# A change to a kernel

A Trainium2 kernel in raw Bass. Each change is traced through the code before it is run; then its result is given, and at the end why.

## The inputs

From the reference program:

~~~python
kernel_name = 'mk_early_fusion_d1_tok_img256_r4_fdeaf4'
~~~

The reference program's inputs, by name, type and shape:

~~~text
x: float32 [8, 64, 128, 64]
txt: float32 [8, 32, 64]
L0_tok_W: float32 [64, 1152]
L0_attn_w_qkv: float32 [192, 64]
L0_attn_w_proj: float32 [64, 64]
L0_attn_b_proj: float32 [64]
L0_ffn_gate_w: float32 [64, 8]
L0_ffn_gate_b: float32 [8]
L0_ffn_W1: float32 [8, 64, 128]
L0_ffn_b1: float32 [8, 128]
L0_ffn_W2: float32 [8, 128, 64]
L0_ffn_b2: float32 [8, 64]
~~~

## The kernel

This version passes the check below. Parts that the changes do not touch are left out, as marked.

~~~python
from contextlib import ExitStack
import concourse.bass as bass
from concourse import mybir
F32 = mybir.dt.float32
BF16 = mybir.dt.bfloat16
I32 = mybir.dt.int32
ALU = mybir.AluOpType
ACT = mybir.ActivationFunctionType
AX = mybir.AxisListType
P = 128
B, C, T, V = 8, 64, 128, 64
TXT = 32
D = 64
PATCH, STRIDE = 16, 8
NPATCH = T // STRIDE
NFREQ = PATCH // 2 + 1
IMG = V * NPATCH
L = IMG + TXT
H, DH = 4, 16
E, HID = 8, 128
PAIRS = B // 2
CH = L // 3
NCH = 3
QTP = IMG // P + 1
LP = QTP * P
KT = IMG // P
HALF = IMG // 2
SCALE = float(DH) ** -0.5
EPS = 1e-5
ROWS = 6 * DH
UNITS = NCH * (1 + KT * H)
GROUPS = NCH * KT
QT = H * KT
MAXU = 2 * QT + 2 + NCH
PARTS = [(0, 0), (0, 1), (1, 0), (0, 2), (1, 1), (2, 0)]
C_ID, C_CENTRE, C_MEAN, C_DEN, C_FOLD, C_DFT, C_ORDER, C_TAIL = 0, 128, 256, 384, 512, 576, 592, 600
C_COLS = 632
AT_VALUES = [0, 3]
AT_RECIP = 5
AT_FINISH = [15, 18, 21, 24, 27, 30]
AT_EMBED = [list(range(32, 47, 2)), list(range(48, 63, 2))]
AT_TOKENISE = [AT_EMBED[0][-1], AT_EMBED[1][-1], 65, 67, 69, 71, 74, 77, 79, 81]
FIRST_MAX = 14
AT_SHIFT = FIRST_MAX + 71
AT_PROJECT = {"odd": [34, 37, 40], "even": [88, 91, 94]}
EARLY_PROJECT = [4, 7, 10]
EARLY_VALUES = [13, 16]
EARLY_EMBED = [list(range(20, 35, 2)), list(range(36, 51, 2))]
EARLY_TOKENISE = [EARLY_EMBED[0][-1], EARLY_EMBED[1][-1], 51, 52, 54, 56, 58, 61, 63, 65]
PV_LAG = 2 * H
N_SETUP = 11
SHIFT_DMAS = 3
N_FFN = 8
PRESETS = 21
USES = {"tokenise": 10, "project": 3, "values": 2, "shift": 1, "finish": 6}
def build(nc, x, txt, tok_w, w_qkv, w_proj, b_proj, gate_w, gate_b, w1, b1, w2, b2, consts, out):
    with ExitStack() as ctx:
        def sb(name, shape, dt=F32):
            return ctx.enter_context(nc.sbuf_tensor(name, shape, dt))
        def bank(name):
            return ctx.enter_context(nc.psum_tensor(name, [P, 512], F32))
        def sem(name):
            return ctx.enter_context(nc.semaphore(name))
        cw_dram = nc.dram_tensor("gates_by_expert", [E, B * L], F32, kind="Internal").ap()
# ... lines 65 to 75 left out
        projT = sb("projT", [P, D])
        proj_bias = sb("proj_bias", [P, 1])
        gate_sb = sb("gate_sb", [P, E])
        gate_bias = sb("gate_bias", [P, E])
        w1_sb = sb("w1_sb", [P, E, HID])
        w01, w10, w20 = [sb(name, [P, E, HID], BF16) for name in ("w01", "w10", "w20")]
        w2_sb = sb("w2_sb", [P, E, D])
        biases = sb("biases", [P, E + E // 2])
        b1_sb, b2_sb = biases[:, 0:E], biases[:, E:E + E // 2]
        bias_in = sb("bias_in", [E + E // 2, P])
        tok_m = sb("tok_m", [P, 8, D])
        h2_all = sb("h2_all", [P, PAIRS, L])
        xc = sb("xc", [P, L])
        sq = sb("sq", [P, L])
        xn = sb("xn", [P, L])
        roots = sb("roots", [P, 2 * KT + 2])
        root_work = sb("root_work", [P, 2, 2 * KT + 2])
        qk_part = x_part = [sb(f"part{i}", [P, L], BF16) for i in range(3)]
        x_rest = sq
        TILES = 2 * KT + 2
        gate_pair = sb("gate_pair", [P, 2, E])
        logits = sb("logits", [P, TILES, E])
        gate_e = sb("gate_e", [P, TILES, E])
        rest = sb("rest", [P, TILES, E])
        hit = sb("hit", [P, TILES, E])
# ... lines 101 to 104 left out
        cw_tail = sb("cw_tail", [2 * E, TXT])
        banks = [bank(f"bank{i}") for i in range(8)]
        score_bank = banks[0:3]
        o_bank = banks[3]
        max_bank = banks[4:7]
        side_bank = banks[7]
        setup_loaded = sem("setup_loaded")
        ffn_loaded = sem("ffn_loaded")
# ... lines 113 to 121 left out
        h_stored = sem("h_stored")
# ... lines 123 to 134 left out
        exp_done = sem("exp_done")
        pv_done = sem("pv_done")
        o_ready = sem("o_ready")
        o_free = sem("o_free")
        den_moved = sem("den_moved")
        recip_done = sem("recip_done")
        recip_moved = sem("recip_moved")
        on_ready = sem("on_ready")
        norm_full = sem("norm_full")
        norm_read = sem("norm_read")
        x_part0 = sem("x_part0")
        x_split = sem("x_split")
        x_stacked = sem("x_stacked")
        gate_step = sem("gate_step")
        gate_exp = sem("gate_exp")
        cw_stored = sem("cw_stored")
        cw_loaded = [sem("cw_loaded0"), sem("cw_loaded1")]
        h2_loaded = [sem("h2_loaded0"), sem("h2_loaded1")]
        hid_full = sem("hid_full")
        gelu_done = sem("gelu_done")
        y_full = sem("y_full")
        y_read = sem("y_read")
        summed = sem("summed")
        out_full = sem("out_full")
        out_read = sem("out_read")
        out_stored = sem("out_stored")
        zeroed = sem("zeroed")
        phase1 = ExitStack()
        def sb1(name, shape, dt=F32):
            return phase1.enter_context(nc.sbuf_tensor(name, shape, dt))
        xt = [sb1(f"x{i}", [P, NPATCH + 1, 4, V]) for i in range(2)]
        text_in = sb1("text_in", [TXT, 2, D])
        h_new = sb1("h_new", [P, L])
        h_res = sb1("h_res", [P, L])
        qk_rest = sb1("qk_rest", [P, L])
        qs = [sb1(f"q_stack{i}", [P, H, LP], BF16) for i in range(2)]
        ks = [sb1(f"k_stack{i}", [P, H, LP], BF16) for i in range(2)]
        v_tiles = [sb1(f"v_tiles{i}", [P, KT, H, 32]) for i in range(2)]
        v_tail = [sb1(f"v_tail{i}", [P, P]) for i in range(2)]
        max_parts = sb1("max_parts", [P, QT, 3])
        max_tail = sb1("max_tail", [P, NCH])
        negm = sb1("negm", [P, 2, P])
        m_part = sb1("m_part", [H * QTP, 3, P], BF16)
        m_rest = sb1("m_rest", [H * QTP, P])
        probs = sb1("probs", [P, 3, H, CH])
        tok_in = probs[0:2 * NFREQ, :, :, :].rearrange("r i h l -> r (i h l)")[:, 0:D * C]\
            .rearrange("r (d c) -> r d c", c=C)
        probs_tail = [sb1(f"probs_tail{i}", [P, CH]) for i in range(NCH)]
        ot = [sb1(f"heads_out{i}", [P, L]) for i in range(2)]
        den = sb1("den", [P, H * L // P])
        recip_rows = sb1("recip_rows", [P, L])
        recip = sb1("recip", [P, L])
        on = sb1("on", [P, L])
        g_values0 = USES["tokenise"] + USES["project"]
        g_project1 = g_values0 + USES["values"]
        g_values1 = g_project1 + USES["project"]
        g_tokenise1 = g_values1 + USES["values"]
        g_shift0 = g_tokenise1 + USES["tokenise"]
        g_slot0 = g_shift0 + 1
        per_slot = USES["values"] + USES["finish"] + USES["shift"] + USES["project"]
        g_slot1 = g_slot0 + USES["shift"] + USES["project"]
        per_round = 2 * per_slot + USES["tokenise"]
        def slot_plan(odd, q):
            return (2 * q + 1, g_slot1 + per_round * q) if odd else (2 * q + 2, g_slot1 + per_slot + per_round * q)
        def side_steps(u, stages, b, par, q, g):
            ahead = q + 1 if par else q + 2
            order = []
            if u == 0:
                for i in range(2):
                    if "maxima" in stages:
                        order.append(("stack", i, b + 1, 1 - par, q + 1, g))
                    if "finish" in stages:
                        order.append(("spread", i, b - 1, 1 - par, q, g))
            if u == AT_RECIP and "finish" in stages:
                order.append(("recip", 0, b - 1, 1 - par, q, g))
            if u == 0 and "load" in stages:
                order.append(("load", 0, None, None, q + 2, g))
            for stage, at, t, tpar, pair in (("values", AT_VALUES, b + 1, 1 - par, q + 1),
                                             ("finish", AT_FINISH, b - 1, 1 - par, q),
                                             ("tokenise", AT_TOKENISE, None, None, q + 2),
                                             ("project", AT_PROJECT["odd"] if par else [], b + 2, par, ahead),
                                             ("shift", [AT_SHIFT], b + 1, 1 - par, q + 1),
                                             ("project", [] if par else AT_PROJECT["even"], b + 2, par, ahead)):
                if stage in stages:
                    if u in at:
                        order.append((stage, at.index(u), t, tpar, pair, g))
                    if stage == "tokenise":
                        for i in range(2):
                            if u in AT_EMBED[i][:-1]:
                                order.append(("embed", (i, AT_EMBED[i].index(u)), None, None, pair, g))
                    if at:
                        g = g + USES[stage]
            if "maxima" in stages and FIRST_MAX <= u < FIRST_MAX + MAXU:
                order.append(("maxima", u - FIRST_MAX, b + 1, 1 - par, q + 1, g))
            return order
        FIRST_NORM = {10: [("centre", 0)], 12: [("centre", 1)], 14: [("centre", 2)], 18: [("roots", 0)],
# ... lines 231 to 234 left out
        NEXT = ("values", "maxima", "shift")
        BESIDE = {0: ("maxima", "shift", "project"), "odd": NEXT + ("load", "project", "finish"),
                  "even": NEXT + ("project", "finish", "tokenise"), 5: NEXT + ("project", "finish"),
                  6: NEXT + ("finish",), 7: ("finish",)}
        def run_phase1(eng, attend_unit, side, after_slot, norm_step=None):
            def slot(b, par, q, g, stages):
                for u in range(UNITS):
                    attend_unit(b, par, u, g)
                    for step in side_steps(u, stages, b, par, q, g):
                        side(*step)
                    if isinstance(b, int) and b == B - 1 and norm_step:
                        for name, i in FIRST_NORM.get(u, []):
                            norm_step(eng, name, i, 0)
                after_slot(b, par)
            for i in range(USES["tokenise"]):
                for j in range(7 if i < 2 else 0):
                    side("embed", (i, j), None, None, 0, 0)
                side("tokenise", i, None, None, 0, 0)
            for i in range(USES["project"]):
                side("project", i, 0, 0, 0, USES["tokenise"])
            for i in range(2):
                side("stack", i, 0, 0, 0, 0)
            for i in range(USES["values"]):
                side("values", i, 0, 0, 0, g_values0)
            for u in range(MAXU):
                side("maxima", u, 0, 0, 0, g_project1)
                if u in EARLY_PROJECT:
                    side("project", EARLY_PROJECT.index(u), 1, 1, 0, g_project1)
                if u in EARLY_VALUES:
                    side("values", EARLY_VALUES.index(u), 1, 1, 0, g_values1)
                for i, at in enumerate(EARLY_TOKENISE):
                    if i < 2 and u in EARLY_EMBED[i][:-1]:
                        side("embed", (i, EARLY_EMBED[i].index(u)), None, None, 1, g_tokenise1)
                    if u == at:
                        side("tokenise", i, None, None, 1, g_tokenise1)
            side("shift", 0, 0, 0, 0, g_shift0)
            slot(0, 0, -1, g_slot0, BESIDE[0])
            with eng.Fori(0, 2) as q:
                b, g = slot_plan(True, q)
                slot(b, 1, q, g, BESIDE["odd"])
                b, g = slot_plan(False, q)
                slot(b, 0, q, g, BESIDE["even"])
            b, g = slot_plan(True, 2)
            slot(b, 1, 2, g, BESIDE[5])
            slot(6, 0, 2, g + per_slot, BESIDE[6])
            g7 = g + 2 * per_slot - USES["project"]
            slot(7, 1, 3, g7, BESIDE[7])
            for stage, i in (("spread", 0), ("recip", 0), ("spread", 1)):
                side(stage, i, 7, 1, 3, g7)
            for i in range(USES["finish"]):
                side("finish", i, 7, 1, 3, g7 + USES["finish"])
        def at_least(eng, s, value):
            if not isinstance(value, int) or value > 0:
                eng.wait_ge(s, value)
        def in_prologue(g):
            return isinstance(g, int) and g < g_values0
        def step_bank(i, g):
            return banks[(g + i) % 8] if in_prologue(g) else side_bank
        def all_free(i, g):
            return in_prologue(g) and g + i in (1, 2, 4, 5, 8, 9, 11, 12)
        def full(eng, i, g):
            eng.wait_ge(side_full, g + i + 1)
            return step_bank(i, g)
        def freed(eng, i, g):
            at_least(eng, side_free, g + i + 1)
        X_DMAS = 9
        ROOT_STEPS = 12
        chunk = [slice(c * CH, (c + 1) * CH) for c in range(NCH)]
        NORM_TILES = [slice(P * t, min(P * t + P, L)) for t in range(KT + 1)]
        WIDE = 3 * P
        wide = [slice(WIDE * i, min(WIDE * i + WIDE, L)) for i in range(NCH)]
        def token_variances(bank, squares):
            for t, tokens in enumerate(NORM_TILES):
                rows = slice(0, tokens.stop - tokens.start)
                last = nc.tensor.matmul(bank[rows, 2 * t:2 * t + 2], squares[:, tokens], mean[:, 0:P:D],
                                        start=True, stop=True)
            return last
        def inverse_roots(dve, y, work, bank, done, n):
            v, t = work[:, 0, :], work[:, 1, :]
            base = ROOT_STEPS * n
            full, tail = slice(0, 2 * KT), slice(2 * KT, 2 * KT + 2)
            nc.vector.tensor_scalar(v[:, full], bank[:, full], EPS, None, ALU.add).then_inc(done, 1)
            nc.vector.tensor_scalar(v[0:TXT, tail], bank[0:TXT, tail], EPS, None, ALU.add).then_inc(done, 1)
# ... lines 318 to 322 left out
            for newton in range(3):
# ... lines 324 to 331 left out
                    last.then_inc(done, 1)
                step += 3
            return last
        def spread_roots(bank, roots, i):
            for t in range(3 * i, 3 * i + 3):
                tokens = NORM_TILES[t]
                n = tokens.stop - tokens.start
                for bp in range(2):
                    last = nc.tensor.matmul(bank[D * bp:D * bp + D, tokens.start - WIDE * i:tokens.stop - WIDE * i],
                                            roots[0:n, 2 * t + bp:2 * t + bp + 1].broadcast_to([n, D]),
                                            ident[0:n, 0:n], start=True, stop=True)
            return last
        X_STACKS = 8
        KPB = NCH * E
        YPB = KPB // 2
        NORM_FILLS = 2 * NCH + 3
        ROOTS, GATES, TURN = NCH, 2 * NCH + 1, 2 * NCH + 2
        CHOICE = 17
        order = cst[:, C_ORDER:C_ORDER + E]
        def norm_bank(p, fill):
            return banks[4 + fill % 3] if isinstance(p, int) and p == 0 else banks[7]
        def over_slots(ap):
            return ap.unsqueeze(1).broadcast_to([P, TILES, E])
        def over_experts(ap):
            return ap.broadcast_to([P, TILES, E])
        def norm_scalar(act, name, i, p):
            if name == "centre":
                if i == 0:
                    at_least(act, x_split, 3 * p)
                act.wait_ge(norm_full, NORM_FILLS * p + i + 1)
                src = norm_bank(p, i)[:, 0:CH]
                nc.scalar.activation(xc[:, chunk[i]], src, ACT.Copy)
                nc.scalar.activation(sq[:, chunk[i]], src, ACT.Square).then_inc(norm_read, 1)
            elif name == "gates":
                act.wait_ge(norm_read, NORM_FILLS * p + GATES)
                at_least(act, x_stacked, 16 * X_STACKS * p)
                nc.scalar.activation(x_part[0][:, :], xn[:, :], ACT.Copy).then_inc(x_part0, 1)
            elif (name, i) == ("choose", 1):
                act.wait_ge(gate_step, CHOICE * p + 2)
                nc.scalar.activation(gate_e[:, :, :], gate_e[:, :, :], ACT.Exp).then_inc(gate_exp, 1)
        v = nc.vector
        lg = logits[:, :, :]
        CHOOSE = [
            lambda: v.tensor_reduce(top[:, :, :], lg, AX.X, ALU.max),
            lambda: v.tensor_tensor(gate_e[:, :, :], lg, over_experts(top[:, :, :]), ALU.subtract),
            lambda: v.tensor_tensor(hit[:, :, :], lg, over_experts(top[:, :, :]), ALU.is_equal),
            lambda: v.tensor_tensor(hit[:, :, :], hit[:, :, :], over_slots(order), ALU.mult),
            lambda: v.tensor_reduce(top[:, :, :], hit[:, :, :], AX.X, ALU.max),
# ... lines 380 to 393 left out
        def norm_vector(dve, name, i, p):
            if name == "centre" and isinstance(p, int) and p == 0:
                if i == 0:
# ... lines 397 to 400 left out
                    for bp in range(2):
                        rows = slice(D * bp, D * bp + D)
                        v.tensor_copy(gate_pair[rows, bp, :], gate_sb[rows, :]).then_inc(zeroed, 1)
            elif name == "roots":
                dve.wait_ge(norm_full, NORM_FILLS * p + ROOTS + 1)
# ... lines 406 to 432 left out
            elif name == "split":
# ... lines 434 to 436 left out
                elif i == 1:
                    dve.wait_ge(x_split, 3 * p + 1)
                    ins = v.tensor_copy(x_part[1][:, :], x_rest[:, :])
                else:
                    dve.wait_ge(x_split, 3 * p + 2)
                    ins = v.tensor_tensor(x_part[2][:, :], x_rest[:, :], x_part[1][:, :], ALU.subtract)
                ins.then_inc(x_split, 1)
            elif name == "turn":
                dve.wait_ge(norm_full, NORM_FILLS * p + TURN + 1)
                at_least(dve, cw_stored, 16 * 3 * p)
                bank = norm_bank(p, TURN)
                v.tensor_copy(cw_t[:, :], bank[:, 0:P])
                v.tensor_copy(cw_tail[:, :], bank[0:2 * E, P:P + TXT]).then_inc(norm_read, 1)
        def norm_tensor(pe, name, i, p):
            fill = {"centre": i, "roots": ROOTS, "scale": ROOTS + 1 + i, "gates": GATES, "turn": TURN}.get(name)
            if fill is None:
                return
            bank = norm_bank(p, fill)
            if not (isinstance(p, int) and p == 0 and name in ("centre", "scale") and i > 0):
                at_least(pe, norm_read, NORM_FILLS * p + fill)
            if name == "centre":
                if i == 0:
                    if isinstance(p, int) and p == 0:
                        pe.wait_ge(h_stored, 16)
                    at_least(pe, out_read, 2 * p - 3)
                last = nc.tensor.matmul(bank[:, 0:CH], centre,
                                        h2_all[:, bass.ds(p, 1), chunk[i]].rearrange("p o l -> p (o l)"),
                                        start=True, stop=True)
            elif name == "roots":
                last = token_variances(bank, sq)
            elif name == "scale":
                last = spread_roots(bank, roots, i)
            elif name == "gates":
                pe.wait_ge(zeroed, 4)
                at_least(pe, out_read, 2 * p - 2)
                for t in range(KT):
                    nc.tensor.matmul(bank[:, 2 * E * t:2 * E * t + 2 * E], xn[:, P * t:P * t + P],
                                     gate_pair[:, :, :].rearrange("p b e -> p (b e)"), start=True, stop=True)
                last = nc.tensor.matmul(bank[0:TXT, P:P + 2 * E], xn[:, IMG:L],
                                        gate_pair[:, :, :].rearrange("p b e -> p (b e)"), start=True, stop=True)
            else:
                pe.wait_ge(gate_step, CHOICE * (p + 1))
                nc.tensor.transpose(bank[:, 0:P], hit[:, 0:2 * KT, :].rearrange("p t e -> p (t e)"), ident)
# ... lines 480 to 483 left out
        def store_gates(sp, p):
            sp.wait_ge(norm_read, NORM_FILLS * (p + 1))
            for bp in range(2):
                first = L * (2 * p + bp)
                sp.dma_start(cw_dram[:, first:first + IMG].rearrange("e (t j) -> t e j", t=KT),
                             cw_t[D * bp:D * bp + D, :]).then_inc(cw_stored, 16)
            sp.dma_start(cw_dram.rearrange("e (b l) -> b e l", b=B)[2 * p:2 * p + 2, :, IMG:L], cw_tail[:, :])\
              .then_inc(cw_stored, 16)
            sp.wait_ge(cw_stored, 16 * 3 * (p + 1))
        with nc.Block() as block:
            @block.sync
            def _(sp):
                def load_x(pair):
                    for bp in range(2):
                        src = x[bass.ds(2 * pair + bp, 1)].rearrange("o c t v -> (o c) t v")
                        for th in range(2):
                            part = slice(C * th, C * th + C)
                            sp.dma_start(xt[bp][part, 0:NPATCH, :, :],
                                         src.rearrange("c (j h t) v -> h c j t v", h=2, t=4)[th])\
                              .then_inc(x_loaded, 16)
                            sp.dma_start(xt[bp][part, NPATCH, :, :],
                                         src[:, T - 1:T, :].broadcast_to([C, 4, V])).then_inc(x_loaded, 16)
                    sp.dma_start(text_in[:, :, :], txt[bass.ds(2 * pair, 2)].rearrange("b t d -> t b d"))\
                      .then_inc(x_loaded, 16)
# ... lines 508 to 514 left out
                for half in range(2):
                    sp.dma_start(v_in[:, half, :], w_qkv[2 * D:3 * D, :]).then_inc(setup_loaded, 16)
                sp.dma_start(bias_in[0:E, :], b1).then_inc(setup_loaded, 16)
                sp.dma_start(bias_in[E:E + E // 2, :], b2.rearrange("(k o) n -> k (o n)", o=2))\
# ... lines 519 to 522 left out
                for half in range(2):
                    rows = slice(D * half, D * half + D)
                    sp.dma_start(proj_bias[rows, :], b_proj.rearrange("(n o) -> n o", o=1)).then_inc(ffn_loaded, 16)
                    sp.dma_start(gate_sb[rows, :], gate_w).then_inc(ffn_loaded, 16)
                    sp.dma_start(w1_sb[rows, :, :], w1.rearrange("e c n -> c e n")).then_inc(ffn_loaded, 16)
                sp.dma_start(gate_bias[:, :], gate_b.rearrange("(o e) -> o e", o=1).broadcast_to([P, E]))\
                  .then_inc(ffn_loaded, 16)
                sp.dma_start(w2_sb[:, :, :], w2.rearrange("e n c -> n e c")).then_inc(ffn_loaded, 16)
                def stack_parts(par, products):
                    for n in products:
                        a, k = PARTS[n]
                        rows = slice(DH * n, DH * n + DH)
                        sp.dma_start(qs[par][rows, :, 0:L], qk_part[a][0:D, :]).then_inc(stacked, 16)
                        sp.dma_start(ks[par][rows, :, 0:L], qk_part[k][D:P, :]).then_inc(stacked, 16)
                def attend_unit(b, par, u, g):
                    pass
                def side(stage, i, t, par, pair, g):
                    if (stage, i) == ("spread", 0):
                        sp.wait_ge(o_free, NCH * (t + 1))
                        sp.dma_start(den[:, :], ot[par][DH:P:32, :]).then_inc(den_moved, 16)
                    elif stage == "spread":
                        sp.wait_ge(recip_done, t + 1)
                        sp.dma_start(recip_rows[DH:P:32, :], den[:, :]).then_inc(recip_moved, 16)
                    elif (stage, i) == ("stack", 0):
                        attended, split = UNITS * (t - 1), NCH * (t + 1)
                        at_least(sp, scores_ready, attended)
                        sp.wait_ge(part1_done, split)
                        sp.wait_ge(part2_done, split)
                        sp.wait_ge(part3_done, split)
                        stack_parts(par, range(3))
                    elif stage == "stack":
                        stack_parts(par, range(3, 6))
                    elif stage == "shift":
                        sp.wait_ge(shift_step, 3 * (t + 1))
                        for n in range(3):
                            row = slice(ROWS + n, ROWS + n + 1)
                            sp.dma_start(qs[par][row, :, :], m_part[:, n, :]).then_inc(shifted, 16)
                    elif stage == "load":
                        sp.wait_ge(side_free, g)
                        load_x(pair)
                    elif stage == "tokenise" and isinstance(pair, int) and pair == 0 and i == 2:
                        sp.wait_ge(side_full, 3)
                        load_x(1)
                    elif stage == "tokenise" and isinstance(pair, int) and pair == 0 and i == 3:
                        freed(sp, 2, g)
                        sp.dma_start(h_res[:, :], h_new[:, :]).then_inc(h_copied, 16)
                    elif stage == "finish" and i == 5 and par == 1:
                        freed(sp, 5, g)
                        sp.dma_start(h2_all[:, bass.ds(pair, 1), :].rearrange("p o l -> p (o l)"), h_res[:, :])\
                          .then_inc(h_stored, 16)
                        sp.wait_ge(h_stored, 16 * (pair + 1))
                        if not (isinstance(t, int) and t == B - 1):
                            sp.dma_start(h_res[:, :], h_new[:, :]).then_inc(h_copied, 16)
                run_phase1(nc.sync, attend_unit, side, lambda b, par: None,
                           lambda eng, name, i, p: store_gates(sp, p) if name == "turn" else None)
                sp.wait_ge(ffn_loaded, 16 * N_FFN)
            @block.gpsimd
            def _(pool):
                def side(stage, i, t, par, pair, g):
                    if stage == "project":
                        pool.wait_ge(part2_done, NCH * t + i + 1)
                        at_least(pool, stacked, 16 * 12 * t)
                        nc.gpsimd.tensor_tensor(qk_part[2][:, chunk[i]], qk_rest[:, chunk[i]], qk_part[1][:, chunk[i]],
                                                ALU.subtract).then_inc(part3_done, 1)
                    elif stage == "finish" and i % 2 == 0:
                        freed(pool, i, g)
                        c = i // 2
                        nc.gpsimd.tensor_tensor(on[:, chunk[c]], ot[par][:, chunk[c]], recip[:, chunk[c]], ALU.mult)\
                          .then_inc(on_ready, 1)
                run_phase1(nc.gpsimd, lambda b, par, u, g: None, side, lambda b, par: None)
            @block.scalar
            def _(act):
                act.wait_ge(setup_psum, 1)
                nc.scalar.activation(qkT[:, :], banks[0][:, 0:P], ACT.Copy)
                act.wait_ge(preset, 2)
                for i in range(2):
                    rows = slice(D * i, D * i + D)
                    nc.scalar.activation(vT[rows, i, :], banks[0][rows, P:P + D], ACT.Copy)
                nc.scalar.activation(biases[:, :], banks[0][:, 2 * P:2 * P + E + E // 2], ACT.Copy)
                nc.scalar.activation(projT[:, :], banks[0][:, P + D:P + 2 * D], ACT.Copy).then_inc(setup_done, 1)
                def evacuate_o(b, par, qc):
                    act.wait_ge(o_ready, NCH * b + qc + 1)
                    nc.scalar.activation(ot[par][:, chunk[qc]], o_bank[:, 0:CH], ACT.Copy).then_inc(o_free, 1)
                def attend_unit(b, par, u, g):
                    qc, r = divmod(u, 1 + KT * H)
                    act.wait_ge(scores_ready, UNITS * b + u + 1)
                    src = score_bank[u % 3][:, 0:CH]
                    if r == 0:
                        nc.scalar.activation(probs_tail[qc][:, :], src, ACT.Exp, scale=SCALE).then_inc(exp_done, 1)
                        return
                    kt, h = divmod(r - 1, H)
                    group = KT * qc + kt
                    if h == 0:
                        at_least(act, pv_done, GROUPS * b + group - 2)
                    nc.scalar.activation(probs[:, group % 3, h, :], src, ACT.Exp, scale=SCALE).then_inc(exp_done, 1)
                    if r == 6 and qc > 0:
                        evacuate_o(b, par, qc - 1)
                def side(stage, i, t, par, pair, g):
                    if stage == "project":
                        bank = full(act, i, g)
                        at_least(act, stacked, 16 * 12 * t)
                        nc.scalar.activation(qk_part[0][:, chunk[i]], bank[:, 0:CH], ACT.Copy).then_inc(part1_done, 1)
                    elif stage == "values":
                        bank = full(act, i, g)
                        if i == 0:
                            nc.scalar.activation(v_tiles[par][:, :, :, 0:DH].rearrange("p k h d -> p (k h) d"),
                                                 bank[:, :].rearrange("p (k d) -> p k d", d=DH), ACT.Copy)\
                              .then_inc(side_free, 1)
                        else:
                            for h in range(H):
                                rows = slice(32 * h, 32 * h + 32)
                                last = nc.scalar.activation(v_tail[par][rows, 32 * h:32 * h + DH], bank[rows, 0:DH], ACT.Copy)
                            last.then_inc(side_free, 1)
                    elif stage == "tokenise" and i in (0, 2):
                        bank = full(act, i, g)
                        at_least(act, h_copied, 16 * pair)
                        cols, n = (slice(0, HALF), HALF) if i == 0 else (slice(IMG, L), TXT)
                        nc.scalar.activation(h_new[:, cols], bank[:, 0:n], ACT.Copy).then_inc(side_free, 1)
                    elif stage == "tokenise" and 3 <= i < 6:
                        c = i - 3
                        bank = full(act, i, g)
                        nc.scalar.activation(xc[:, chunk[c]], bank[:, 0:CH], ACT.Copy)
                        nc.scalar.activation(sq[:, chunk[c]], bank[:, 0:CH], ACT.Square).then_inc(side_free, 1)
                    elif stage == "finish" and i % 2 == 0:
                        bank = full(act, i, g)
                        nc.scalar.activation(recip[:, chunk[i // 2]], bank[:, 0:CH], ACT.Copy).then_inc(side_free, 1)
                run_phase1(nc.scalar, attend_unit, side, lambda b, par: evacuate_o(b, par, NCH - 1), norm_scalar)
            @block.vector
            def _(dve):
# ... lines 652 to 667 left out
                nc.vector.tensor_copy(tok_m[:, :, :].rearrange("p k d -> p d k"),
                                      banks[1][:, :].rearrange("p (d k) -> p d k", k=8)).then_inc(setup_done, 1)
                def side(stage, i, t, par, pair, g):
                    if stage == "recip":
                        dve.wait_ge(den_moved, 16 * (t + 1))
# ... lines 673 to 724 left out
                    elif stage == "tokenise" and i == 6:
                        inverse_roots(dve, roots[:, :], root_work, full(dve, i, g), roots_step, pair).then_inc(side_free, 1)
                    elif stage == "tokenise" and i > 6:
                        bank, tokens = full(dve, i, g), wide[i - 7]
                        nc.vector.tensor_tensor(xn[:, tokens], xc[:, tokens], bank[:, 0:tokens.stop - tokens.start],
                                                ALU.mult).then_inc(side_free, 1)
                    elif stage == "finish":
                        c = i // 2
                        if i % 2 == 1:
                            bank = full(dve, i, g)
                            rows = slice(D * par, D * par + D)
                            dve.wait_ge(h_copied, 16 * (pair + 1))
                            dve.wait_ge(ffn_loaded, 16 * N_FFN)
                            nc.vector.scalar_tensor_tensor(out=h_res[rows, chunk[c]], in0=bank[rows, 0:CH],
# ... lines 739 to 760 left out
            def _(pe):
# ... lines 762 to 791 left out
                def attend_unit(b, par, u, g):
# ... lines 793 to 807 left out
                    if chunk_of >= 0 and step % H == 0 and step < H * KT:
                        heads_times_v(b, par, KT * chunk_of + step // H, g)
                def embed(bank, half, part):
                    next_block, t4 = divmod(part, 4)
                    first = NPATCH // 2 * half + next_block
                    for bp in range(2):
                        last = nc.tensor.matmul(bank[D * bp:D * bp + D, :], tok_m[:, part, :],
                                                xt[bp][:, first:first + NPATCH // 2, t4, :],
                                                start=(part == 0), stop=(part == 7), skip_group_check=True)
                    return last
                def side(stage, i, t, par, pair, g):
                    rows = None if par is None else slice(D * par, D * par + D)
                    if stage == "maxima":
# ... lines 821 to 842 left out
                    if stage == "embed":
                        half, part = i
                        if part == 0:
                            if half == 0:
                                pe.wait_ge(x_loaded, 16 * X_DMAS * (pair + 1))
                            if not all_free(half, g):
                                freed(pe, half - 1, g)
# ... lines 850 to 898 left out
        x01 = sb("x01", [P, B, L], BF16)
        x02 = sb("x02", [P, B, L], BF16)
# ... lines 901 to 907 left out
        AT_NORM = {0: [("centre", 0)], 1: [("centre", 1)], 2: [("centre", 2)],
# ... lines 909 to 912 left out
        FOLD_LAST, FOLD_FIRST = 8, 20
        def run_phase2(eng, product, norm_step, fold_batch, step_first=False):
            def pair(n):
                ends = isinstance(n, int) and n == PAIRS - 1
                for m in range(2 * YPB):
                    bp, place = divmod(m, YPB)
                    c, k = divmod(place, 4)
                    if not step_first:
                        product(2 * n + bp, bp, c, k, n)
                    for name, i in [] if ends else AT_NORM.get(m, []):
                        norm_step(eng, name, i, n + 1)
                    if step_first:
                        product(2 * n + bp, bp, c, k, n)
                    if m == FOLD_LAST and not (isinstance(n, int) and n == 0):
                        fold_batch(2 * n - 1, 1, NORM_FILLS * (n + 1) + (0 if ends else GATES))
                    if m == FOLD_FIRST:
                        fold_batch(2 * n, 0, NORM_FILLS * (n + 1) + (0 if ends else NORM_FILLS))
            pair(0)
            with eng.Fori(1, PAIRS - 1) as n:
                pair(n)
            pair(PAIRS - 1)
        with nc.Block() as block:
            @block.sync
            def _(sp):
                def stack(p):
                    sp.wait_ge(x_split, 3 * p + 3)
                    for bp in range(2):
                        rows = slice(D * bp, D * bp + D)
                        for half, to, part in ((0, x01, 0), (1, x01, 1), (0, x02, 0), (1, x02, 2)):
                            sp.dma_start(to[D * half:D * half + D, 2 * p + bp, :], x_part[part][rows, :])\
                              .then_inc(x_stacked, 16)
                def load_gates(b):
                    at_least(sp, y_read, YPB * (b - 1))
                    for o in range(2):
                        src = cw_dram.rearrange("(k o) (b l) -> o b k l", o=2, b=B)[o, b]
                        sp.dma_start(cwb[b % 2][D * o:D * o + D, :, :],
                                     src.unsqueeze(0).broadcast_to([D, E // 2, L])).then_inc(cw_loaded[b % 2], 16)
                def load_h2(b):
                    rows = slice(D * (b % 2), D * (b % 2) + D)
                    sp.dma_start(h2[b % 2][:, :], h2_all[rows, b // 2, :]).then_inc(h2_loaded[b % 2], 16)
                def store(b):
                    sp.wait_ge(out_read, b + 1)
                    rows = out[b, 0:IMG, :].rearrange("(v t o) c -> o v t c", t=KT, o=2)
                    for o in range(2):
                        sp.dma_start(rows[o], outs[b % 2][V * o:V * o + V, :, :]).then_inc(out_stored, 16)
                    sp.dma_start(out[b, IMG:L, :], out_tail[b % 2][:, :]).then_inc(out_stored, 16)
                    sp.wait_ge(out_stored, 16 * 3 * (b + 1))
                    if b + 2 < B:
                        load_h2(b + 2)
                for b in range(2):
                    load_h2(b)
                stack(0)
                load_gates(0)
                for n in range(PAIRS):
                    load_gates(2 * n + 1)
                    if n > 0:
                        store(2 * n - 1)
                    if n + 1 < PAIRS:
                        stack(n + 1)
                        store_gates(sp, n + 1)
                        load_gates(2 * n + 2)
                    store(2 * n)
                store(B - 1)
            @block.gpsimd
            def _(pool):
                def product(b, bp, c, k, n):
                    if k == 0:
                        return
                    dst = acc[:, bp, chunk[c]]
                    first = YPB * b + 4 * c
                    if (c, k) == (0, 1):
                        at_least(pool, out_full, b - 1)
                    at_least(pool, summed, first + k - 1)
                    pool.wait_ge(y_read, first + k + 1)
                    nc.gpsimd.tensor_tensor(dst, prod[:, 0, :] if k == 1 else dst, prod[:, k, :], ALU.add)\
                      .then_inc(summed, 1)
                    if k == 3:
                        if c == 0:
                            pool.wait_ge(h2_loaded[bp], 16 * (n + 1))
                        pool.wait_ge(summed, first + 3)
                        nc.gpsimd.tensor_tensor(acc[0:D, bp, chunk[c]], acc[0:D, bp, chunk[c]], h2[bp][:, chunk[c]],
                                                ALU.add).then_inc(summed, 1)
                run_phase2(nc.gpsimd, product, lambda eng, name, i, p: None, lambda b, bp, fills: None, step_first=True)
            @block.scalar
            def _(act):
                def product(b, bp, c, k, n):
                    for e in (2 * k, 2 * k + 1):
                        act.wait_ge(hid_full, KPB * b + E * c + e + 1)
                        at_least(act, y_full, YPB * b + (E * c + e) // 2 - 1)
                        nc.scalar.activation(hid[:, e % 4, :], banks[e % 4][:, 0:CH], ACT.Gelu,
                                             bias=b1_sb[:, e:e + 1]).then_inc(gelu_done, 1)
                def evacuate_out(b, bp, fills):
                    act.wait_ge(out_full, b + 1)
                    nc.scalar.activation(outs[bp][:, :, :].rearrange("p t c -> p (t c)"), banks[6][:, :], ACT.Copy)
                    nc.scalar.activation(out_tail[bp][:, :], banks[7][0:TXT, 0:D], ACT.Copy).then_inc(out_read, 1)
                run_phase2(nc.scalar, product, norm_scalar, evacuate_out)
                evacuate_out(B - 1, 1, 0)
            @block.vector
            def _(dve):
                def product(b, bp, c, k, n):
                    if (c, k) == (0, 0):
                        dve.wait_ge(cw_loaded[bp], 16 * 2 * (n + 1))
                    dve.wait_ge(y_full, YPB * b + 4 * c + k + 1)
                    at_least(dve, summed, YPB * b + 4 * (c - 1) + max(k, 1))
                    nc.vector.scalar_tensor_tensor(out=prod[:, k, :], in0=banks[4 + k % 2][:, 0:CH], scalar=b2_sb[:, k:k + 1],
                                           in1=cwb[bp][:, k, chunk[c]], op0=ALU.add, op1=ALU.mult).then_inc(y_read, 1)
                run_phase2(nc.vector, product, norm_vector, lambda b, bp, fills: None, step_first=True)
            @block.tensor
            def _(pe):
                def experts_out(b, bp, c, k):
                    pe.wait_ge(gelu_done, KPB * b + E * c + 2 * k + 2)
                    at_least(pe, y_read, YPB * b + 4 * c + k - 1)
                    for o in range(2):
                        e = 2 * k + o
                        last = nc.tensor.matmul(banks[4 + k % 2][D * o:D * o + D, 0:CH], w2_sb[:, e, :],
                                                hid[:, e % 4, :], start=True, stop=True)
                    last.then_inc(y_full, 1)
                def product(b, bp, c, k, n):
                    if (bp, c, k) == (0, 0, 0):
                        pe.wait_ge(x_stacked, 16 * X_STACKS * (n + 1))
                        if isinstance(n, int) and n == 0:
                            pe.wait_ge(w_split, 7)
                    for e in (2 * k, 2 * k + 1):
                        at_least(pe, gelu_done, KPB * b + E * c + e - 3)
                        for i, (w, xs) in enumerate(((w01, x01), (w10, x01), (w20, x02))):
                            last = nc.tensor.matmul(banks[e % 4][:, 0:CH], w[:, e, :],
                                                    xs[:, bass.ds(b, 1), chunk[c]].rearrange("p o l -> p (o l)"),
                                                    start=(i == 0), stop=(i == 2))
                        last.then_inc(hid_full, 1)
                    if k > 0:
                        experts_out(b, bp, c, k - 1)
                    elif c > 0:
                        experts_out(b, bp, c - 1, 3)
                    elif bp > 0 or not (isinstance(n, int) and n == 0):
                        experts_out(b - 1, 1 - bp, NCH - 1, 3)
                def fold_batch(b, bp, fills):
                    pe.wait_ge(norm_read, fills)
                    at_least(pe, out_read, b)
                    pe.wait_ge(summed, YPB * (b + 1))
                    for t in range(KT):
                        nc.tensor.matmul(banks[6][:, D * t:D * t + D], acc[:, bp, P * t:P * t + P], fold,
                                         start=True, stop=True)
                    nc.tensor.matmul(banks[7][0:TXT, 0:D], acc[:, bp, IMG:L], fold, start=True, stop=True)\
                      .then_inc(out_full, 1)
                run_phase2(nc.tensor, product, norm_tensor, fold_batch)
                experts_out(B - 1, 1, NCH - 1, 3)
                fold_batch(B - 1, 1, NORM_FILLS * PAIRS)
# ... lines 1060 to 1076 left out
_INS = ["x", "txt", "L0_tok_W", "L0_attn_w_qkv", "L0_attn_w_proj", "L0_attn_b_proj", "L0_ffn_gate_w",
        "L0_ffn_gate_b", "L0_ffn_W1", "L0_ffn_b1", "L0_ffn_W2", "L0_ffn_b2"]
def kernel(**inputs):
    import numpy as np
    import concourse.bacc as bacc
    from concourse.bass_utils import run_bass_kernel_spmd
    nc = bacc.Bacc("TRN2", target_bir_lowering=False, num_devices=1)
    arrays = {f"in_{name}": np.ascontiguousarray(inputs[name]) for name in _INS}
    arrays["in_constants"] = constants()
    args = [nc.dram_tensor(n, a.shape, mybir.dt.from_np(a.dtype), kind="ExternalInput").ap() for n, a in arrays.items()]
    out = nc.dram_tensor("out_0", (B, L, D), F32, kind="ExternalOutput").ap()
    build(nc, *args, out)
    return run_bass_kernel_spmd(nc, [arrays], core_ids=[0]).results[0]["out_0"]
~~~

## The check

Each version is built for the chip and then run in the instruction-level simulator with its race detector on. The run must end, and the outputs must be finite and agree with the reference within bounds. A version can fail by a data race, a semaphore race, a deadlock, NaN or inf, wrong values, a read of memory that it has not written, or a refusal by the build. The simulator fills memory that was never written with NaN and refuses most reads of bytes that still belong to an earlier tile.

## Change 1, to the kernel above

~~~diff
--- before.py
+++ after.py
@@ -85,6 +85,7 @@
         bias_in = sb("bias_in", [E + E // 2, P])
         tok_m = sb("tok_m", [P, 8, D])
         h2_all = sb("h2_all", [P, PAIRS, L])
+        h_res = sb("h_res", [P, L])
         xc = sb("xc", [P, L])
         sq = sb("sq", [P, L])
         xn = sb("xn", [P, L])
@@ -144,7 +145,7 @@
         norm_read = sem("norm_read")
         x_part0 = sem("x_part0")
         x_split = sem("x_split")
-        x_stacked = sem("x_stacked")
+        x_stacked = [sem("x_stacked0"), sem("x_stacked1")]
         gate_step = sem("gate_step")
         gate_exp = sem("gate_exp")
         cw_stored = sem("cw_stored")
@@ -165,7 +166,6 @@
         xt = [sb1(f"x{i}", [P, NPATCH + 1, 4, V]) for i in range(2)]
         text_in = sb1("text_in", [TXT, 2, D])
         h_new = sb1("h_new", [P, L])
-        h_res = sb1("h_res", [P, L])
         qk_rest = sb1("qk_rest", [P, L])
         qs = [sb1(f"q_stack{i}", [P, H, LP], BF16) for i in range(2)]
         ks = [sb1(f"k_stack{i}", [P, H, LP], BF16) for i in range(2)]
@@ -194,6 +194,7 @@
         per_slot = USES["values"] + USES["finish"] + USES["shift"] + USES["project"]
         g_slot1 = g_slot0 + USES["shift"] + USES["project"]
         per_round = 2 * per_slot + USES["tokenise"]
+        g_epilogue = g_slot1 + 2 * per_round + 2 * per_slot - USES["project"] + USES["finish"]
         def slot_plan(odd, q):
             return (2 * q + 1, g_slot1 + per_round * q) if odd else (2 * q + 2, g_slot1 + per_slot + per_round * q)
         def side_steps(u, stages, b, par, q, g):
@@ -282,16 +283,19 @@
             for stage, i in (("spread", 0), ("recip", 0), ("spread", 1)):
                 side(stage, i, 7, 1, 3, g7)
             for i in range(USES["finish"]):
-                side("finish", i, 7, 1, 3, g7 + USES["finish"])
+                side("finish", i, 7, 1, 3, g_epilogue)
+            assert g_epilogue == g7 + USES["finish"]
         def at_least(eng, s, value):
             if not isinstance(value, int) or value > 0:
                 eng.wait_ge(s, value)
         def in_prologue(g):
             return isinstance(g, int) and g < g_values0
+        def in_epilogue(g):
+            return isinstance(g, int) and g == g_epilogue
         def step_bank(i, g):
-            return banks[(g + i) % 8] if in_prologue(g) else side_bank
+            return banks[(g + i) % 8] if in_prologue(g) else banks[i] if in_epilogue(g) else side_bank
         def all_free(i, g):
-            return in_prologue(g) and g + i in (1, 2, 4, 5, 8, 9, 11, 12)
+            return in_prologue(g) and g + i in (1, 2, 4, 5, 8, 9, 11, 12) or in_epilogue(g) and i in (2, 4)
         def full(eng, i, g):
             eng.wait_ge(side_full, g + i + 1)
             return step_bank(i, g)
@@ -341,7 +345,7 @@
                                             roots[0:n, 2 * t + bp:2 * t + bp + 1].broadcast_to([n, D]),
                                             ident[0:n, 0:n], start=True, stop=True)
             return last
-        X_STACKS = 8
+        X_STACKS = 4
         KPB = NCH * E
         YPB = KPB // 2
         NORM_FILLS = 2 * NCH + 3
@@ -364,7 +368,8 @@
                 nc.scalar.activation(sq[:, chunk[i]], src, ACT.Square).then_inc(norm_read, 1)
             elif name == "gates":
                 act.wait_ge(norm_read, NORM_FILLS * p + GATES)
-                at_least(act, x_stacked, 16 * X_STACKS * p)
+                for stacks in x_stacked:
+                    at_least(act, stacks, 16 * X_STACKS * p)
                 nc.scalar.activation(x_part[0][:, :], xn[:, :], ACT.Copy).then_inc(x_part0, 1)
             elif (name, i) == ("choose", 1):
                 act.wait_ge(gate_step, CHOICE * p + 2)
@@ -456,8 +461,7 @@
                 at_least(pe, norm_read, NORM_FILLS * p + fill)
             if name == "centre":
                 if i == 0:
-                    if isinstance(p, int) and p == 0:
-                        pe.wait_ge(h_stored, 16)
+                    pe.wait_ge(h_stored, 16 * (p + 1))
                     at_least(pe, out_read, 2 * p - 3)
                 last = nc.tensor.matmul(bank[:, 0:CH], centre,
                                         h2_all[:, bass.ds(p, 1), chunk[i]].rearrange("p o l -> p (o l)"),
@@ -570,8 +574,8 @@
                         freed(sp, 5, g)
                         sp.dma_start(h2_all[:, bass.ds(pair, 1), :].rearrange("p o l -> p (o l)"), h_res[:, :])\
                           .then_inc(h_stored, 16)
-                        sp.wait_ge(h_stored, 16 * (pair + 1))
                         if not (isinstance(t, int) and t == B - 1):
+                            sp.wait_ge(h_stored, 16 * (pair + 1))
                             sp.dma_start(h_res[:, :], h_new[:, :]).then_inc(h_copied, 16)
                 run_phase1(nc.sync, attend_unit, side, lambda b, par: None,
                            lambda eng, name, i, p: store_gates(sp, p) if name == "turn" else None)
@@ -934,13 +938,12 @@
         with nc.Block() as block:
             @block.sync
             def _(sp):
-                def stack(p):
-                    sp.wait_ge(x_split, 3 * p + 3)
-                    for bp in range(2):
-                        rows = slice(D * bp, D * bp + D)
-                        for half, to, part in ((0, x01, 0), (1, x01, 1), (0, x02, 0), (1, x02, 2)):
-                            sp.dma_start(to[D * half:D * half + D, 2 * p + bp, :], x_part[part][rows, :])\
-                              .then_inc(x_stacked, 16)
+                def stack(b):
+                    sp.wait_ge(x_split, 3 * (b // 2) + 3)
+                    rows = slice(D * (b % 2), D * (b % 2) + D)
+                    for half, to, part in ((0, x01, 0), (1, x01, 1), (0, x02, 0), (1, x02, 2)):
+                        sp.dma_start(to[D * half:D * half + D, b, :], x_part[part][rows, :])\
+                          .then_inc(x_stacked[b % 2], 16)
                 def load_gates(b):
                     at_least(sp, y_read, YPB * (b - 1))
                     for o in range(2):
@@ -959,16 +962,18 @@
                     sp.wait_ge(out_stored, 16 * 3 * (b + 1))
                     if b + 2 < B:
                         load_h2(b + 2)
+                stack(0)
+                load_gates(0)
+                stack(1)
                 for b in range(2):
                     load_h2(b)
-                stack(0)
-                load_gates(0)
                 for n in range(PAIRS):
                     load_gates(2 * n + 1)
                     if n > 0:
                         store(2 * n - 1)
                     if n + 1 < PAIRS:
-                        stack(n + 1)
+                        stack(2 * n + 2)
+                        stack(2 * n + 3)
                         store_gates(sp, n + 1)
                         load_gates(2 * n + 2)
                     store(2 * n)
@@ -1028,9 +1033,9 @@
                                                 hid[:, e % 4, :], start=True, stop=True)
                     last.then_inc(y_full, 1)
                 def product(b, bp, c, k, n):
-                    if (bp, c, k) == (0, 0, 0):
-                        pe.wait_ge(x_stacked, 16 * X_STACKS * (n + 1))
-                        if isinstance(n, int) and n == 0:
+                    if (c, k) == (0, 0):
+                        pe.wait_ge(x_stacked[bp], 16 * X_STACKS * (n + 1))
+                        if isinstance(b, int) and b == 0:
                             pe.wait_ge(w_split, 7)
                     for e in (2 * k, 2 * k + 1):
                         at_least(pe, gelu_done, KPB * b + E * c + e - 3)
~~~

### Trace

1. The diff in order.
- `h_res` [P, L] F32 moves from `sb1` to `sb`.
- `x_stacked` becomes two semaphores.
- `g_epilogue` is added, and the last six `finish` steps pass it, with an assert.
- `in_epilogue` is added. `step_bank` gives `banks[i]` there, and `all_free` is true for i 2 and 4.
- `X_STACKS` goes from 8 to 4, and ACT `gates` waits on both semaphores.
- PE `centre` waits `h_stored` 16*(p+1) for every p.
- SP drops the `h_stored` wait after the last store.
- `stack` works per batch, and the SP order at the phase 2 start changes.
- PE `product` waits `x_stacked[bp]` at (c,k)==(0,0). The `w_split` wait moves to b == 0.

Left out in part are PE `side`, `norm_vector`, `FIRST_NORM`, `AT_NORM`, `attend_unit` and some phase 2 buffers. None of these is guessed at.

2. Space. L = 1056, so `h_res` is 4224 bytes. The phase 1 total is unchanged by the move. Phase 2 grows by 4224 bytes. Its visible large buffers, `x01` and `x02`, take 33792 bytes together, against more than 130000 bytes of `sb1` buffers that were released: `xt` 34816, the stacks 36864, `probs` 16896 and others. The full phase 2 total cannot be formed, but nothing points near the limit.

3. Does g_epilogue equal the real counter? USES gives per_slot = 2+6+1+3 = 12. The tail has g = g_slot1 + 2*per_round, and g7 = g + 24 - 3. g_epilogue is g_slot1 + 2*per_round + 24 - 3 + 6 = g7 + 6, so the assert holds. Could another step carry that int? Slot 6 starts at g+12 = g7-9, with values at g7-9, finish at g7-7 and shift at g7-1. Slot 7 finish carries g7. Loop values of g are not ints. Only the epilogue matches.

4. Are banks 0 to 3 idle when PE writes them? Slot 7's last units are 96, 97 and 98, in banks 0, 1 and 2, all read by ACT `Exp`. Then `after_slot` runs `evacuate_o(7, par, 2)`, which reads bank 3 and increments `o_free` to 24. ACT is strict FIFO, so that completion follows the Exp reads. SP `spread` 0 waits `o_free` >= NCH*8 = 24, then moves `den`. DVE waits `den_moved` 128 and gives `recip_done`. SP waits `recip_done` 8 and fills `recip_rows`, incrementing `recip_moved`. PE's step 0 consumes `recip_rows`. Its wait line is left out and untouched by the diff. A bank written after that data arrives is written after all four were read.

5. Are banks 4 and 5 idle? The p = 0 norm fills use `banks[4 + fill % 3]`. Bank 4 takes fills 0, 3, 6; bank 5 takes 1, 4, 7; bank 6 takes 2, 5, 8. PE waits `norm_read` >= 8 before `turn` (fill 8) in slot 7. By then all eight fills 0..7 have been read, so banks 4 and 5 are free. The unread turn is in bank 6, which i = 0..5 never names. The maxima stop with slot 6, before the norm fills use these banks.

6. What of skipping the free wait at i = 2 and 4? Can ACT's free of step 2 stand in for DVE's free of step 1?
- The increments are: 0 ACT, 1 DVE, 2 ACT, 3 DVE, 4 ACT, 5 DVE.
- Pool i=0 waits g+1. Step 1 needs `on_ready` from Pool i=0, and step 2 follows step 1 on PE. Only step 0 can meet that wait.
- Pool i=2 and PE i=3 wait g+3. Step 3 needs Pool's second `on_ready`, so 0, 1 and 2 must all have freed.
- Pool i=4 and PE i=5 wait g+5. Step 5 needs Pool's third product, so 0..4 are all in.
- SP `freed(5)` waits g+6, which is everything.

No wait accepts a substitute. The order of 1 against 2 is open, but both are needed for g+3.

7. Data under the overlap. Step 2 writes `recip` chunk 1 while step 1 uses `on` chunk 0 and `h_res` chunk 0. The chunks and banks differ (2 against 1). Steps 3 and 4 use banks 3 and 4, again apart. ACT and DVE both take the bank from `full`, which uses `step_bank`, so readers follow the new mapping. PE's own selection is left out. At i = 0 `all_free` is false, so the epilogue still follows slot 7's last use of bank 7.

8. The removed `h_stored` wait. The last store (t = 7, pair 3) reads `h_res` after side_free reached g_epilogue+6. It may be in flight into phase 2. Its source is now persistent and has no later writer. Its destination is `h2_all` pair 3. Who reads that?
- PE `centre` p=3 waits 64. It runs in pair(2).
- `load_h2(6)` is issued in `store(4)`, after `out_read` >= 5. That needs `out_full` 5, from PE `fold_batch(4)` at m = 20 of pair(2). PE handles `centre` i=0 in `AT_NORM` at m = 0 of that pair, after `h_stored` 64. Ordered.
- `load_h2(7)` follows in `store(5)`.

Pairs 0 to 2 are still awaited by SP (16, 32, 48) before `h_res` is reloaded, so `load_h2(0)` to `load_h2(5)` are safe.

9. Can the new PE waits hang or be met wrongly? p = 0..3 asks 16, 32, 48, 64, and four stores give 64. The fourth is issued only after SP saw 48, so no partial counts mix.

10. Stacks. Batch b issues four DMAs on `x_stacked[b % 2]`, 64 per pair, against 16*X_STACKS*(n+1): 64, 128, 192, 256. Can the next pair's increments meet an old wait? `stack(2n+2)` waits x_split 3(n+1)+3. The split of p=n+1 follows `x_part0`, issued by ACT `gates` only after both semaphores reached 64(n+1). The old DMAs have all landed, so no mixing. The same double wait guards the overwrite of `x_part[0]`. `x_part[1]` and `x_part[2]` are written further down the x_split chain, whose first link is left out.

11. Readers of `x01` and `x02`. For b = 2n, PE waits `x_stacked[0]` at bp=0. For b = 2n+1 it waits `x_stacked[1]` at bp=1, before the first matmul. Trips: n=0 asks 64 and 64, n=2 asks 192, n=3 asks 256. `w_split` is waited at b=0, the first product, and later work on PE follows it.

12. SP order. `stack(0)` waits x_split 3, as the old order did before `load_gates(0)`. `stack(1)` waits the same value. `load_gates(0)` has value -12, so no wait. `load_h2(0)` and `load_h2(1)` wait on nothing and precede every `store`, while Pool waits `h2_loaded` only at k = 3. The two stacks of pair n+1 stand where the one stood, before `store_gates`. No new cycle.

13. Leftover uses of `x_stacked` as one semaphore: none in the printed lines. The semaphore total grows by one.

14. Weighing. No fault was found. The riskiest new access is PE writing banks 0 to 5 in the epilogue. It is closed by SP's `o_free` wait through the reciprocal chain and by PE's `norm_read` >= 8 before `turn`. Next is the store left in flight across the block end, closed by `pe.wait_ge(h_stored, 16 * (p + 1))` and the persistent `h_res`. The remaining doubt lies in the left-out PE lines. The forecast is a pass.

Verdict before the run: it passes the check (chance of passing: 88 in 100).

### Result

The version passed the check.

## Why change 1 passed

A near version failed with a semaphore race:

~~~text
SemaphoreRace: PE (I-10483) waits for semaphore $136 x_stacked >= 64, which can be met by SP (I-8880) (incremented it to 16), SP (I-8881) (incremented it to 32), SP (I-8882) (incremented it to 48), SP (I-8883) (incremented it to 64) and also by SP (I-8882) (incremented it to 48), SP (I-8883) (incremented it to 64), SP (I-8887) (incremented it to 80), SP (I-8888) (incremented it to 96): on hardware the wait may pass after either.
~~~

From that version to this one:

~~~diff
--- before.py
+++ after.py
@@ -146,5 +146,5 @@
         x_part0 = sem("x_part0")
         x_split = sem("x_split")
-        x_stacked = sem("x_stacked")
+        x_stacked = [sem("x_stacked0"), sem("x_stacked1")]
         gate_step = sem("gate_step")
         gate_exp = sem("gate_exp")
@@ -369,5 +369,6 @@
             elif name == "gates":
                 act.wait_ge(norm_read, NORM_FILLS * p + GATES)
-                at_least(act, x_stacked, 16 * X_STACKS * 2 * p)
+                for stacks in x_stacked:
+                    at_least(act, stacks, 16 * X_STACKS * p)
                 nc.scalar.activation(x_part[0][:, :], xn[:, :], ACT.Copy).then_inc(x_part0, 1)
             elif (name, i) == ("choose", 1):
@@ -942,5 +943,6 @@
                     rows = slice(D * (b % 2), D * (b % 2) + D)
                     for half, to, part in ((0, x01, 0), (1, x01, 1), (0, x02, 0), (1, x02, 2)):
-                        sp.dma_start(to[D * half:D * half + D, b, :], x_part[part][rows, :]).then_inc(x_stacked, 16)
+                        sp.dma_start(to[D * half:D * half + D, b, :], x_part[part][rows, :])\
+                          .then_inc(x_stacked[b % 2], 16)
                 def load_gates(b):
                     at_least(sp, y_read, YPB * (b - 1))
@@ -1033,5 +1035,5 @@
                 def product(b, bp, c, k, n):
                     if (c, k) == (0, 0):
-                        pe.wait_ge(x_stacked, 16 * X_STACKS * (b + 1))
+                        pe.wait_ge(x_stacked[bp], 16 * X_STACKS * (n + 1))
                         if isinstance(b, int) and b == 0:
                             pe.wait_ge(w_split, 7)
~~~

The easiest place to break was the split of each pair's stacking into two batches. SP issues `stack(0)`, `load_gates(0)` and `stack(1)` with no wait for completed DMAs between them, so eight stack DMAs can be in flight while PE wants only batch 0's four.

In the near version all eight raised one `x_stacked`, and PE waited `16 * X_STACKS * (b + 1)`, which is 64 for b = 0. The message says that 64 can be met by I-8880 to I-8883, and also by a set that holds I-8887 and I-8888. The latter are likely from `stack(1)`. PE could then read `x01` or `x02` before batch 0 had landed.

Here `.then_inc(x_stacked[b % 2], 16)` and `pe.wait_ge(x_stacked[bp], 16 * X_STACKS * (n + 1))` give each batch of a pair its own count. Four DMAs make exactly 64, so all four must be complete. Before pair p is split, ACT `gates` waits for both semaphores at 64p, so two pairs do not mix. The line that ties the split to `x_part0` is left out.

The deciding rule is in the message, and the Trainium skill's DMA page agrees: DMAs in flight that share a semaphore can fill each other's count. The pass alone settles nothing about the chip.

The trace in hindsight. The forecast was right. Step 10 decided it: four DMAs per semaphore give 64, 128, 192 and 256, and both waits in ACT `gates` keep pairs apart. Step 11 puts each PE wait before its batch's matmuls. The trace asked only about the next pair's increments, not about the other batch of the same pair, and step 14 ranked the epilogue banks and the late store as riskier.



Steps 4, 6 and 7 rest on left-out PE lines for `recip_rows`, `on_ready` and the bank choice; step 5 on `FIRST_NORM`; step 10 on the first link of `x_split`. The pass settles these, and the open space total of step 2, for the build and simulator only.

To carry over. When one group of DMAs is split so that a consumer waits for part of it, check whether the other part can be in flight on the same semaphore before the first part has landed; if it can, a threshold for the first part does not show that those DMAs landed.
